# A change to a kernel

A Trainium2 kernel in raw Bass for eight cores. Each change is traced through the code before it is run; then its result is given, and at the end why.

## The inputs

From the reference program:

~~~python
kernel_name = 'mk_recurrent_d1_jaxref_1024_2bf1dd'
~~~

The reference program's inputs, by name, type and shape, before any split over the cores:

~~~text
L0_attn_u: float32 [8, 4096, 1024]
L0_attn_in_proj_w: float32 [4240, 1024]
L0_attn_conv_w: float32 [2176, 4]
L0_attn_conv_b: float32 [2176]
L0_attn_conv_w_bw: float32 [2176, 4]
L0_attn_conv_b_bw: float32 [2176]
L0_attn_dt_bias: float32 [16]
L0_attn_dt_bias_bw: float32 [16]
L0_attn_A_log: float32 [16]
L0_attn_A_b_log: float32 [16]
L0_attn_D: float32 [16]
L0_attn_D_b: float32 [16]
L0_attn_norm_w: float32 [2048]
L0_attn_out_proj_w: float32 [1024, 2048]
L0_ffn_weight: float32 [1024, 1024]
L0_ffn_bias: float32 [1024]
~~~

## The kernel

This version passes the check below. Parts that the changes do not touch are left out, as marked.

~~~python
import numpy as np
import ml_dtypes
from contextlib import ExitStack
import concourse.bass as bass
import concourse.mybir as mybir
from concourse.bass_utils import run_bass_kernel_spmd
F32 = mybir.dt.float32
BF16 = mybir.dt.bfloat16
FP8 = mybir.dt.float8e4
I32 = mybir.dt.int32
AF = mybir.ActivationFunctionType
ALU = mybir.AluOpType
BF = ml_dtypes.bfloat16
D = 1024
L = 4096
DIN = 2048
NH = 16
G = 256
NG = L // G
Q = 128
NC = L // Q
NEG = -1.0e30
EPS = 1e-5
TINY = 1e-30
ENGINES = ("pe", "act", "dve", "pool", "sp")
class Unit:
    def __init__(self, eng, steps, after, us, land, table, slot, turn, rank):
        self.eng, self.steps, self.after = eng, steps, after
        self.us, self.land, self.table, self.slot = us, land, table, slot
        self.turn, self.rank = turn, rank
        self.value = 0
        self.waits = []
        self.seen = {}
def flat(tokens):
    for t in tokens:
        if t is None:
            continue
        if isinstance(t, (list, tuple)):
            yield from flat(t)
        else:
            yield t
class Plan:
    def __init__(self):
        self.units = []
        self.turn = 0
        self.rank = None
    def put(self, eng, steps, after, us, table=None):
        if not isinstance(steps, list):
            steps = [steps]
        rank = self.turn if self.rank is None else self.rank
        land = 0.25 if eng == "pe" else 0.12
        self.units.append(Unit(eng, steps, sorted(set(flat(after))), us, land, table, None,
                               self.turn, rank))
        return len(self.units) - 1
    def dma(self, eng, slot, step, after, kb, us=0.5, rate=180.0, lat=None):
        land = lat or 2.0 + kb / rate
        rank = self.turn if self.rank is None else self.rank
        self.units.append(Unit(eng, [step], sorted(set(flat(after))), us, land, None, slot,
                               self.turn, rank))
        return len(self.units) - 1
    def settle(self, i, know, count):
        u = self.units[i]
        for t in sorted(u.after, key=lambda t: -self.done[t]):
            p = self.units[t]
            name = p.slot or p.eng
            if know.get(name, 0) < p.value:
                if u.eng != "pe" or name != "pe":
                    u.waits.append((name, p.value, p.seen.get("pe", 0)))
                for k, v in p.seen.items():
                    if know.get(k, 0) < v:
# ... lines 71 to 76 left out
    def queues(self):
# ... lines 78 to 88 left out
        free = dict.fromkeys(ENGINES, 0.0)
# ... lines 90 to 96 left out
        for _ in range(n):
# ... lines 98 to 108 left out
            now = [x for x in ready if x[1] <= at]
            def rank(x):
                return self.units[x[0]].rank, x[0]
            pick = min(now, key=rank)
# ... lines 113 to 116 left out
            self.settle(i, know[e], count)
            cost += (0.1 if e == "pe" else 0.06) * len(u.waits)
            if u.table is not None and u.table != table:
                cost += 1.3
# ... lines 121 to 132 left out
    def emit(self, eng, handle, sems, queue):
# ... lines 134 to 139 left out
        for n, u in enumerate(units):
# ... lines 141 to 143 left out
            for k, step in enumerate(u.steps):
# ... lines 145 to 147 left out
                last = step(handle)
            last.then_inc(sems[u.slot or u.eng], 16 if u.slot else 1)
class Ring:
    def __init__(self, name, bufs):
        self.name, self.bufs = name, bufs
        self.free = [[] for _ in bufs]
        self.n = 0
    def take(self):
        i = self.n % len(self.bufs)
        self.n += 1
        return i, self.bufs[i], self.free[i]
    def give(self, i, tokens):
        self.free[i] = list(flat([tokens]))
    def all_free(self):
        return list(flat(self.free))
def pe_us(cols):
    return cols / 2300.0
def act_us(n):
    return 0.18 + n * 0.00083
def dve1(n):
    return 0.16 + n * 0.00104
def dve2(n):
    return 0.16 + n * 0.00052
def dve4(n):
    return 0.16 + n * 0.00027
def pool_us(n):
    return 0.3 + n * 0.0027
def build_consts():
# ... lines 176 to 194 left out
    spl[:, 0::2, 64:128] = np.tile(np.eye(64, dtype=BF), (2, 1))[:, None, :]
    c["c_spl"] = spl
    c["c_ii"] = np.tile(np.eye(64, dtype=BF), (2, 1))
# ... lines 198 to 201 left out
def record(nc, dr, A, PS):
    P = Plan()
    put, dma = P.put, P.dma
    ar = A("ar", [128, 8 * 2320 + 8 * 2048], BF16)
    WX = 0
    WZ = 8 * 2320
    cd = A("cd", [128, 72, 64], BF16)
    ii = A("ii", [128, 64], BF16)
    i128 = A("i128", [128, 128], BF16)
# ... lines 211 to 239 left out
    stmp = A("stmp", [128, 1024], F32)
    yzb = [A(f"yz{i}", [128, DIN], BF16) for i in range(3)]
    sq = A("sq", [128, 1024], BF16)
    rhb = [A(f"rh{i}", [128, DIN], BF16) for i in range(2)]
# ... lines 244 to 259 left out
    WF = 0
# ... lines 261 to 264 left out
    WO = WZ
    PJ = Ring("pj", [ps[:, 0:512], ps[:, 512:1024]])
    CV = Ring("cv", [ps[:, 1024:2048]])
    SC = Ring("sc", [ps[:, 2048:3072], ps[:, 3072:4096]])
    U = Ring("u", ub)
    XT = Ring("xt", xt)
    STG = Ring("stg", stg)
    SBC = Ring("sbc", sbc)
    CVX = Ring("cvx", cvx)
    CVB = Ring("cvb", cvb)
    XTM = Ring("xtm", xtm)
    BTM = Ring("btm", btm)
    SZ = Ring("sz", szb)
    E = Ring("e", eb)
    GC = Ring("gc", gcb)
    GB = Ring("g", gb)
    BW = Ring("bw", bwb)
    ST = Ring("st", stt)
    YZ = Ring("yz", yzb[:2])
    UM = Ring("um", [yzb[2][:].bitcast(F32)])
    RH = Ring("rh", [rhb])
    LTS = Ring("lts", lts)
    SPL = Ring("spl", spl)
    CBM = Ring("cbm", cbm)
    DEC = Ring("dec", dec)
    SMS = Ring("sms", sm)
    W = Ring("w", wb)
    RR = Ring("rr", rr)
    QS = Ring("qs", qs)
    XDN = Ring("xdn", [xdn])
    XDT = Ring("xdt", xdt)
    XN = Ring("xn", [xn])
    SQ = Ring("sq", [sq])
    STMP = Ring("stmp", [stmp])
    SCR = Ring("scr", [dr["scr"][i] for i in range(3)])
    def mm(out, lhsT, rhs, start, stop):
        return lambda e: e.matmul(out, lhsT, rhs, start=start, stop=stop)
    def act(out, in_, func, bias=None, scale=None, accum=None):
        kw = {}
        if bias is not None:
            kw["bias"] = bias
        if scale is not None:
            kw["scale"] = scale
        if accum is not None:
            kw["accum_out"] = accum
        return lambda e: e.activation(out, in_, func, **kw)
    def tt(out, a, b, op):
        return lambda e: e.tensor_tensor(out, a, b, op=op)
    def ts(out, a, s1, op0, s2=None, op1=None):
        if op1 is None:
            return lambda e: e.tensor_scalar(out, a, s1, None, op0=op0)
        return lambda e: e.tensor_scalar(out, a, s1, s2, op0=op0, op1=op1)
    def stt_(out, a, s, b, op0, op1):
        return lambda e: e.scalar_tensor_tensor(out, a, s, b, op0=op0, op1=op1)
    def cp(out, a):
        return lambda e: e.tensor_copy(out, a)
    def go(out, in_, **kw):
        return lambda e: e.dma_start(out=out, in_=in_, **kw)
    t_u0 = []
    for i in range(2):
        t_u0.append(dma("sp", f"u{i}", go(ub[i][:], dr["u"][L - (i + 1) * Q:L - i * Q, :]), [], 512,
                        lat=6.0 + 2 * i))
    k_ii = dma("sp", "k0", go(ii[:], dr["c_ii"]), [], 16, lat=8.0)
    k_cw = dma("sp", "k5", go(cwt[:], dr["cw"][1]), [], 36, lat=9.0)
    k_al = dma("sp", "k8", go(nega[:], dr["alog"][1]), [], 16, lat=10.0)
    k_dtb = dma("sp", "k7", go(dbt[:], dr["dtb"][1]), [], 16, lat=12.0)
    k_tri = dma("sp", "k1", go(tri[:], dr["c_tri"][1]), [], 64, lat=14.0)
    k_onf = dma("sp", "k2", go(onesf[:], dr["c_onesf"]), [], 64, lat=16.0)
    k_cb = dma("sp", "k6", go(cbt[:], dr["cb"][1]), [], 9, lat=18.0)
    k_spl = dma("sp", "k12", go(spl[0][:], dr["c_spl"]), [], 128, lat=20.0)
    SPL.free = [[k_spl]]
    c0 = put("dve", lambda e: e.memset(cst[:, 0:1], EPS), [], 0.1)
    c1 = put("dve", lambda e: e.memset(cst[:, 1:2], 1.0), [], 0.1)
    c2 = put("dve", lambda e: e.memset(cst[:, 2:3], TINY), [], 0.1)
    k_cst = [c0, c1, c2]
    epsb, oneb, tinyb = cst[:, 0:1], cst[:, 1:2], cst[:, 2:3]
    wxb = [ar[:, WX + b * 2048:WX + (b + 1) * 2048].rearrange("p (k m) -> p k m", k=8)
           for b in range(9)]
    wdt = ar[:, WX + 9 * 2048:WX + 9 * 2048 + 128].rearrange("p (k m) -> p k m", k=8)
    wzb = [ar[:, WZ + b * 4096:WZ + (b + 1) * 4096].rearrange("p (k m) -> p k m", k=8)
           for b in range(4)]
    k_wdt = dma("pool", "wdt", go(wdt, dr["wdt"]), [], 64, us=1.0, lat=8.0)
    k_wx = [None] * 9
    for n, b in enumerate((8, 0, 1, 2, 3, 4, 5, 6, 7)):
        k_wx[b] = dma("pool", f"wx{b}", go(wxb[b], dr["wx"][b]), [t_u0[0]], 1024, us=0.6,
                      lat=4.0 + 3.4 * n)
    k_i = dma("sp", "k4", go(i128[:], dr["c_i128"]), [k_wx[2]], 32, lat=6.0)
    k_dv = dma("sp", "k9", go(dvt[:], dr["dvec"][1]), [k_wx[2]], 8, lat=7.0)
    k_rh = [dma("sp", f"k11{i}", go(rhb[i][:], dr["c_rh"][1, i]), [k_wx[4]], 512, lat=9.0)
            for i in range(2)]
    RH.free = [k_rh]
    k_wz = []
    for b in range(4):
        k_wz.append(dma("pool", f"wz{b}", go(wzb[b], dr["wz"][b]), [k_wx[7 - 2 * (b == 0)], k_wz[b - 1:b]],
                        2048, us=0.6, lat=9.5))
    k_on3 = dma("sp", "k3", go(on3[:], dr["c_on3"]), [k_wz[3]], 32)
    k_nw = dma("sp", "k10", go(nwt[:], dr["normw"]), [k_wz[3]], 8)
    k_fb = dma("sp", "k13", go(fbs[:], dr["fb"].rearrange("o (p j) -> (o p) j", p=128)), [k_wz[3]], 4)
    tok = k_fb
    P.rank = 3
    for i in range(3):
        c_ = put("dve", cp(fbh[:, i, :], fbs[:]), [tok], 0.19)
        if i < 2:
            tok = put("dve", tt(fbs[:], fbs[:], fbh[:, i, :], ALU.subtract), [c_], 0.19)
    k_fbd = dma("sp", "k14", go(dr["fbd"].rearrange("i (p j) -> p i j", p=128), fbh[:]), [c_], 6)
    P.rank = None
    def conv_weights(k_cw, after):
        out = []
        for j in range(6):
            sl = slice(j * 12, (j + 1) * 12)
            out.append(put("dve", tt(
                cd[:, sl, :], ii[:].unsqueeze(1).broadcast_to([128, 12, 64]),
                cwt[:, sl].unsqueeze(2).broadcast_to([128, 12, 64]), ALU.mult),
                [k_ii, k_cw, after], dve1(768)))
        return out
    def head_params(k_al, k_dv, after, after_dd):
        a = put("act", act(nega[:], nega[:], AF.Exp), [k_al, after], 0.3, table="exp")
        b = put("dve", ts(nega[:], nega[:], -1.0, ALU.mult), [a], 0.19)
        P.rank = P.turn + 1.5
        dd = put("dve", tt(
            ddiag[:], i128[:].unsqueeze(1).broadcast_to([128, NH, 128]),
            dvt[:].unsqueeze(2).broadcast_to([128, NH, 128]), ALU.mult),
            [k_i, k_dv, after_dd], dve1(2048))
        P.rank = None
        return b, dd
    t_cd = conv_weights(k_cw, [])
    t_nega, t_dd = head_params(k_al, k_dv, [], [])
    t_par = {"cd": t_cd, "cb": k_cb, "dtb": k_dtb, "nega": t_nega, "dd": t_dd, "tri": k_tri}
    def layer_norm(ci, xt_i, xt_buf, xt_free):
        ui, u, ufree = U.take()
        if ci >= NC - 2:
            t_u = t_u0[NC - 1 - ci]
        else:
            t_u = dma("sp", f"u{ui}", go(u[:], dr["u"][ci * Q:(ci + 1) * Q, :]), [ufree], 512)
        bn = bns[:, ui, :]
        a = put("dve", lambda e: e.bn_stats(bn[:, 0:6], u[:, 0:512]), [t_u], dve1(512))
        b = put("dve", lambda e: e.bn_stats(bn[:, 6:12], u[:, 512:1024]), [t_u], dve1(512))
        c = put("dve", lambda e: e.bn_aggr(stats[:, ci, 0:2], bn), [a, b], 0.21)
        d = put("act", act(stats[:, ci, 2:3], stats[:, ci, 1:2], AF.Ln, bias=epsb),
                [c, k_cst], 0.3, table="exp")
        f = put("act", act(stats[:, ci, 2:3], stats[:, ci, 2:3], AF.Exp, scale=-0.5), [d], 0.3,
                table="exp")
        xi, x, xfree = XN.take()
        g = put("dve", ts(x[:], u[:], stats[:, ci, 0:1], ALU.subtract, stats[:, ci, 2:3],
                          ALU.mult), [f, xfree], 0.8)
        half = ci % 2
        h = dma("sp", f"xt{xt_i}{half}", go(
            xt_buf[:, :, half * Q:(half + 1) * Q], x[:].rearrange("p (k f) -> p k f", k=8),
            transpose=True), [g, xt_free], 256, us=1.2, rate=100.0)
        XN.give(xi, [h])
        return h, f, (ci, ui, u, g, c, f)
    def ffn_input(ci, ui, u, t_x, t_m, t_r):
        k = put("pool", ts(u[:], u[:], stats[:, ci, 0:1], ALU.subtract), [t_m, t_x], pool_us(700))
        x, i, t_v, t = quantize(u, [k, t_r], ci)
        U.give(ui, [t_v])
        di, d, dfree = XDT.take()
        h = dma("sp", f"xd{di}", go(d[:], x[:].rearrange("p (k f) -> p k f", k=8),
                                   transpose=True), [t, dfree], 256, us=1.2, rate=100.0)
        XDN.give(i, [h])
        s = dma("sp", f"xds{di}", go(dr["sp_xd"][ci], d[:]), [h], 256)
        XDT.give(di, [s])
        return s
    def decays(g, t_dt, par, prev):
        si, s, sfree = SMS.take()
        dts = dtall[:, 2 * g:2 * g + 2, :].rearrange("p c h -> p (c h)")
        x, nx, e1, l1, dt, ln, aa, b32, cums, cumt = [s[:, j, :] for j in range(10)]
        wx_ = e1
        v1 = put("dve", tt(x, dts, dbt[:], ALU.add), [t_dt, par["dtb"], sfree], 0.19)
        v2 = put("dve", stt_(nx, x, -1.0, x, ALU.mult, ALU.min), [v1], 0.19)
        a1 = put("act", act(e1, nx, AF.Exp), [v2], 0.22, table="exp")
        a2 = put("act", act(l1, e1, AF.Ln, bias=oneb), [a1, k_cst], 0.3, table="exp")
        v3 = put("dve", stt_(dt, x, 0.0, l1, ALU.max, ALU.add), [a2], 0.19)
        a3 = put("act", act(ln, dt, AF.Ln, bias=tinyb), [v3], 0.3, table="exp")
        v4 = put("dve", tt(aa, dt, nega[:], ALU.mult), [v3, par["nega"]], 0.19)
        pi, pj, pfree = prev or CV.take()
        p1 = put("pe", [mm(pj[:, 512:544], tri[:], aa, True, True),
                        mm(pj[:, 544:576], onesf[:], aa, True, True)],
                 [v4, par["tri"], k_onf, pfree], 0.5)
        li, sp, lfree = SPL.take()
# ... lines 444 to 448 left out
        v7 = put("dve", tt(wx_, b32, cumt, ALU.add), [v5], 0.19)
        a4 = put("act", act(w[:], wx_, AF.Exp), [v7, wfree], 0.22, table="exp")
        a5 = put("act", [act(
            sview[:, c, 1, 48:64].rearrange("p (j a) -> p a j", j=2),
            cums[:, c * 16:(c + 1) * 16].rearrange("p (a j) -> p a j", j=2), AF.Exp)
            for c in range(2)],
            [v6, lfree], 0.5, table="exp")
        src, tmp, tok = s[:, 7:9, :], s[:, 0:2, :], [v5, v6]
        for i in range(3):
            dst = sview[:, :, :, i * 16:(i + 1) * 16].rearrange("p c q h -> p q c h")
            src4 = src.rearrange("p q (c h) -> p q c h", c=2)
            parts = put("dve", cp(dst, src4), [tok, lfree], 0.21)
            if i < 2:
                tok = put("dve", tt(tmp.rearrange("p q (c h) -> p q c h", c=2), src4, dst,
                                    ALU.subtract), [parts], 0.22)
                src = tmp
        SMS.give(si, [v4, parts, a4, a5])
        ti, lt, tfree = LTS.take()
        t1 = dma("sp", f"lts{ti}", go(lt[:], sp[:].rearrange("p m f -> p (m f)").rearrange(
            "p (m f) -> p m f", f=128), transpose=True), [parts, a5, tfree], 128, us=1.2,
            rate=100.0)
        SPL.give(li, [t1])
        ri, scr, rfree = SCR.take()
        t2 = dma("sp", f"scw{ri}", go(
            scr.rearrange("c r t -> r c t"),
            lt[0:64, :, :].rearrange("p (c q) t -> p c q t", c=2)[:, :, 1, :]), [t1, rfree], 32,
            rate=27.0)
        hi, rh, hfree = RH.take()
        trh = [dma("sp", f"rh{hi}{a}", go(
            rh[a][48:56, :], scr.rearrange("c (i h) t -> (c i) (h t)", i=4)),
            [t2, hfree], 32, rate=20.0) for a in range(2)]
        gi, gt, gfree = GB.take()
        tg = [dma("sp", f"g{gi}{j}", go(
            gt[j * 64:(j + 1) * 64, :, :],
            scr[:, 48 + 8 * j:56 + 8 * j, :].rearrange("c a t -> c (a t)").unsqueeze(0)
            .broadcast_to([64, 2, 1024])), [t2, gfree], 256, rate=80.0) for j in range(2)]
        SCR.give(ri, [trh, tg])
        return {"lt": lt, "t_lt": t1, "lt_i": ti, "w": w, "w_i": wi, "t_w": a4, "t_scr": t2,
                "rh": (hi, rh, trh), "g": (gi, gt, tg)}
    state = {}
    class Scan:
        def __init__(self, c, dc, cg, xm, bm, z, par, anchor):
            self.c, self.dc, self.cg, self.xg, self.bg = c, dc, cg, xm, bm
            self.z, self.par, self.anchor = z, par, anchor
            self.es, self.ds, self.ys, self.gates, self.sqs, self.ms = [], [], [], [], [], []
        def factors(self):
            c, dc, cg = self.c, self.dc, self.cg
            csl = slice(c * Q, (c + 1) * Q)
            _, gt, tg = dc["g"]
            g3 = gt[:, c, :].rearrange("p (a t) -> p a t", a=8)
            self.cf_i, self.cf, free = GC.take()
            self.v0 = put("dve", tt(
                self.cf[:].rearrange("p (a t) -> p a t", a=8), g3,
                cg["cvb"][:, 1, csl].unsqueeze(1).broadcast_to([128, 8, 128]), ALU.mult),
                [tg, cg["t_cvb"], free], dve2(1024))
            self.de_i, self.de, free = DEC.take()
            self.v0b = put("dve", cp(
                self.de[:].unsqueeze(2), g3[:, :, self.anchor:self.anchor + 1]),
                [tg, free], 0.19)
            self.bw_i, self.bw, free = BW.take()
            self.x0 = put("pool", tt(
                self.bw[:].rearrange("p (h n) -> p h n", h=NH),
                self.bg[:, c, 0:64].unsqueeze(1).broadcast_to([128, NH, 64]),
                dc["w"][:, c * 16:(c + 1) * 16].unsqueeze(2).broadcast_to([128, NH, 64]), ALU.mult),
                [cg["t_bt"], dc["t_w"], free], pool_us(1024))
            self.uses = [self.v0, self.v0b]
        def weights(self, hf):
            c, dc = self.c, self.dc
            _, rh, trh = dc["rh"]
            cb, a0 = self.cg["cb"]
            si, sp, sfree = SC.take()
            steps = []
            for q in range(2):
                o = hf * 1024 + q * 512
                for a in range(2):
                    steps.append(mm(sp[a * 64:(a + 1) * 64, q * 512:(q + 1) * 512],
                                    dc["lt"][:, 2 * c, a * 64:(a + 1) * 64],
                                    rh[a][:, o:o + 512], True, True))
            p1 = put("pe", steps, [dc["t_lt"], trh, sfree], pe_us(1024))
            self.ds.append(p1)
            ei, e, efree = E.take()
            a1 = put("act", act(e[:], sp, AF.Exp), [p1, efree], act_us(1024), table="exp")
            SC.give(si, [a1])
            e3 = e[:].rearrange("p (h t) -> p h t", h=8)
            v1 = put("dve", tt(e3, e3, cb[:, c * Q:(c + 1) * Q].unsqueeze(1)
# ... lines 534 to 538 left out
        def outputs(self, hf):
            c, xg = self.c, self.xg
            if not hf:
                self.yz_i, self.yz, self.yz_free = YZ.take()
                self.rr_i, self.rr, self.rr_free = RR.take()
                self.st = state["buf"], state["tok"], state["i"]
            yz, rr_, st = self.yz, self.rr, self.st[0]
            z, t_z = self.z
            si, sp, sfree = SC.take()
            ei, e, t_e = self.es[hf]
            steps = []
            for a in range(4):
                for j in range(2):
                    h = hf * 8 + 2 * a + j
                    steps.append(mm(sp[:, j * 512 + a * 128:j * 512 + (a + 1) * 128],
                                    e[:, (2 * a + j) * 128:(2 * a + j + 1) * 128],
                                    xg[:, h, c, :], a == 0, False))
            p2 = put("pe", steps, [t_e, self.cg["t_x"], sfree], 0.46)
            E.give(ei, [p2])
            steps = []
# ... lines 559 to 636 left out
    def conv_group(dirn, par, quarters, bc, xm, bm):
        out = []
        xi, xbuf, xfree = xm
        t_x = []
        order = list(range(4))
        bi, bbuf, t_b = bc
        def taps(src, t, n, toks, dst, dtoks):
            ci, banks, cfree = CV.take()
            steps = []
            for i in range(0, n, 2):
                for k in range(4):
                    o = 3 - k if dirn else k + 1
                    for j in range(2):
                        for r in range(2):
                            m = r if j == 0 else 1 - r
                            at = j * 512 + i // 2 * G
                            steps.append(mm(banks[m * 64:(m + 1) * 64, at:at + G],
                                            cd[r * 64:(r + 1) * 64, (t + i + j) * 4 + k, :],
                                            src[r * 64:(r + 1) * 64, i + j, o:o + G],
                                            k == 0, k == 3))
            p = put("pe", steps, [toks, par["cd"][t // 3], par["cd"][(t + n - 1) // 3], cfree],
                    pe_us(n * 2 * G))
            ev = []
            for j in range(n):
                at = j % 2 * 512 + j // 2 * G
                ev.append(put("act", act(dst[:, j, :], banks[:, at:at + G], AF.Silu,
                                         bias=cbt[:, t + j:t + j + 1]), [p, dtoks, par["cb"]],
                              act_us(G) + 0.09, table="silu"))
            CV.give(ci, ev)
            return p, ev
        vi, vb, vfree = CVB.take()
# ... lines 668 to 670 left out
        t_bt = dma("sp", f"btm{bmi}", go(bmb[:], vb[:, 0, :].rearrange("p (c f) -> p c f", c=2),
                                        transpose=True), [toks[0], bmfree], 64, us=1.2)
        bc_used = list(used)
        q_used = []
        for q in order:
# ... lines 676 to 678 left out
            pq = [p]
            t = dma("sp", f"xtm{xi}{q}", go(
                xbuf[:, q * 4:(q + 1) * 4, :, :].rearrange("p h c f -> p (h c) f"),
                vx[:].rearrange("p i t -> p (i t)").rearrange("p (m f) -> p m f", f=128),
                transpose=True), [ev, xfree], 256, us=1.2, rate=100.0)
            CVX.give(vxi, [t])
            t_x.append(t)
            q_used.append(pq)
        pi, pj, pfree = PJ.take()
        p0 = put("pe", [mm(pj[:, c * Q:(c + 1) * Q], vb[:, 0, c * Q:(c + 1) * Q],
                           vb[:, 1, c * Q:(c + 1) * Q], True, True) for c in range(2)],
                 [toks, pfree], pe_us(300))
        mi, cb, mfree = CBM.take()
        a0 = put("act", act(cb[:], pj[:, 0:G], AF.Copy, scale=0.5), [p0, mfree], act_us(G))
        PJ.give(pi, [a0])
        return {"cvb": vb, "cvb_i": vi, "t_cvb": toks, "t_x": t_x, "t_bt": t_bt,
                "cb": (cb, a0), "cb_i": mi, "t_cb": p0,
                "q_used": q_used, "bc_used": bc_used}
    def start_state():
        i, buf, free = ST.take()
        t = put("pool", lambda e: e.memset(buf[:], 0.0), [free], 1.0)
        state["i"], state["buf"], state["tok"] = i, buf, t
    start_state()
    spill = {}
    wf_stores = []
    last_a = {}
    def ffn_weight_tile(m):
        mi, u, mfree = UM.take()
        t_u = dma("sp", "um", go(u, dr["fwt"][m * Q:(m + 1) * Q, :]), [mfree], 512)
        x, i, t_v, t = quantize(u, [t_u], None)
        UM.give(mi, [t_v])
        di, d, dfree = XDT.take()
        h = dma("sp", f"xd{di}", go(d[:], x[:].rearrange("p (k f) -> p k f", k=8),
                                   transpose=True), [t, dfree], 256, us=1.2, rate=100.0)
        XDN.give(i, [h])
        s = dma("sp", f"xds{di}", go(dr["wf"][m], d[:]), [h], 256)
        XDT.give(di, [s])
        wf_stores.append(s)
    v8r = Ring("v8", [v8])
    def quantize(src, toks, ci):
        qi, q, qfree = QS.take()
        mx, sc, s64 = [q[:, j, :] for j in range(3)]
        rq = mx
        s3 = src[:].rearrange("p (b f) -> p b f", b=32)
        a = put("dve", lambda e: e.tensor_reduce(mx.unsqueeze(2), s3, axis=mybir.AxisListType.X,
                                                 op=ALU.max, apply_absolute_value=True),
                [toks, qfree], dve1(1024))
        if ci is None:
            b = put("dve", ts(sc, mx, 1.0 / 7.5, ALU.mult, 1e-30, ALU.max), [a], 0.19)
        else:
            b0 = put("dve", ts(sc, mx, stats[:, ci, 2:3], ALU.mult), [a], 0.19)
            b = put("dve", ts(sc, sc, 1.0 / 7.5, ALU.mult, 1e-30, ALU.max), [b0], 0.19)
        c = put("dve", lambda e: e.reciprocal(rq, sc), [b], 0.35)
        if ci is None:
            d = put("dve", ts(rq, rq, 2.0 ** -6, ALU.mult), [c], 0.19)
        else:
            d = put("dve", ts(rq, rq, stats[:, ci, 2:3], ALU.mult, 2.0 ** -6, ALU.mult), [c], 0.19)
        f = put("dve", ts(s64, sc, 64.0, ALU.mult), [b], 0.19)
        vi, v, vfree = v8r.take()
        g = put("dve", lambda e: e.tensor_tensor(
            v[:].rearrange("p (b f) -> p b f", b=32), s3,
            rq.unsqueeze(2).broadcast_to([128, 32, 32]), op=ALU.mult, saturate=False),
            [d, vfree], dve1(1024))
        xi, x, xfree = XDN.take()
        h = put("pool", tt(x[:].rearrange("p (b f) -> p b f", b=32),
                           v[:].rearrange("p (b f) -> p b f", b=32),
                           s64.unsqueeze(2).broadcast_to([128, 32, 32]), ALU.mult),
                [g, f, xfree], pool_us(1024))
        v8r.give(vi, [h])
        QS.give(qi, [h])
        return x, xi, g, h
    wo_casts = []
    halo = {}
    def a_norm(g):
        xi, xt_, xfree = XT.take()
        hs = [layer_norm(2 * g + c, xi, xt_, xfree) for c in (1, 0)]
        last_a["ln"] = [x[1] for x in hs]
        return {"xt": (xi, xt_, [x[0] for x in hs], []), "um": [x[2] for x in hs],
                "xd": []}
    def a_decays(g, fr):
        xi, xt_, t_xt, xt_use = fr["xt"]
        cv = CV.take()
        di, dp, dfree = cv
        steps = []
        for c in range(2):
            for k in range(8):
                steps.append(mm(dp[:, c * 16:(c + 1) * 16], xt_[:, k, c * Q:(c + 1) * Q],
                                wdt[:, k, :], k == 0, k == 7))
        p = put("pe", steps, [t_xt, k_wdt, dfree], 16 * 0.026)
        xt_use.append(p)
        t_dt = put("dve", cp(dtall[:, 2 * g:2 * g + 2, :].rearrange("p c h -> p (c h)"),
                             dp[:, 0:32]), [p], 0.19)
        fr["dc"] = decays(g, t_dt, t_par, cv)
    def a_front(g, fr):
        xi, xt_, t_xt, xt_use = fr["xt"]
        si, sb_, sfree = SBC.take()
        pi, pj, pfree = PJ.take()
        steps = []
        for j in range(2):
            for k in range(8):
                steps.append(mm(pj[:, j * G:(j + 1) * G], wxb[8][:, k, j * 128:(j + 1) * 128],
                                xt_[:, k, :], k == 0, k == 7))
        p = put("pe", steps, [t_xt, k_wx[8], pfree], pe_us(16 * G))
        xt_use.append(p)
        t_sb = put("act", act(sb_[:, :, 0:G], pj.rearrange("p (j t) -> p j t", j=2), AF.Copy),
                   [p, sfree], act_us(512))
        PJ.give(pi, [t_sb])
        if g == NG - 1:
            t_h = put("pool", lambda e: e.memset(sb_[:, :, G:G + 3], 0.0), [sfree], 0.2)
        else:
            hi, nb, nt, keep = halo["bc"]
            t_h = put("pool", cp(sb_[:, :, G:G + 3], nb[:, :, 0:3]), [nt, sfree], 0.2)
            SBC.give(hi, [keep, t_h])
        sp_bc = dma("sp", f"sbs{si}", go(dr["sp_bc"][:, :, g * G:(g + 1) * G], sb_[:, :, 0:G]),
                    [t_sb], 128)
        bc = (si, sb_, [t_sb, t_h])
        quarters, q_keep, sp_x = [], [], []
        for q in range(4):
            qi, qb, qfree = STG.take()
            evs = []
            for i in range(2):
                b = q * 2 + i
                pi, pj, pfree = PJ.take()
                steps = []
                for j in range(2):
                    for k in range(8):
                        steps.append(mm(pj[:, j * G:(j + 1) * G],
                                        wxb[b][:, k, j * 128:(j + 1) * 128], xt_[:, k, :],
                                        k == 0, k == 7))
                p = put("pe", steps, [t_xt, k_wx[b], pfree], pe_us(16 * G))
                xt_use.append(p)
                a = put("act", act(qb[:, 2 * i:2 * i + 2, 0:G],
                                   pj.rearrange("p (j t) -> p j t", j=2), AF.Copy), [p, qfree],
                        act_us(512))
                PJ.give(pi, [a])
                evs.append(a)
            if g == NG - 1:
                t_h = put("pool", lambda e, qb=qb: e.memset(qb[:, :, G:G + 3], 0.0), [qfree], 0.2)
            else:
                hqi, hb, ht, hk = halo[q]
                t_h = put("pool", cp(qb[:, :, G:G + 3], hb[:, :, 0:3]), [ht, qfree], 0.2)
                STG.give(hqi, [hk, t_h])
            s = dma("sp", f"sxs{qi}", go(dr["sp_x"][:, q * 4:(q + 1) * 4, g * G:(g + 1) * G],
                                         qb[:, :, 0:G]), [evs], 256)
            quarters.append((qb, [evs, t_h]))
            q_keep.append((qi, s))
            halo[q] = (qi, qb, evs, None)
            sp_x.append(s)
        halo["bc"] = (si, sb_, t_sb, None)
        last_a["wx"] = list(xt_use)
        spill[g] = {"x": sp_x, "bc": sp_bc, "z": {}, "y": {}, "xd": fr["xd"]}
        fr.update(quarters=quarters, bc=bc, q_keep=q_keep, z={})
    def a_conv(g, fr):
        xm, bm = XTM.take(), BTM.take()
        cg = conv_group(1, t_par, fr["quarters"], fr["bc"], xm, bm)
        for q in range(4):
            halo[q] = halo[q][:3] + ([cg["q_used"][q], fr["q_keep"][q][1]],)
        halo["bc"] = halo["bc"][:3] + ([cg["bc_used"], spill[g]["bc"]],)
        last_a["cd"] = cg["q_used"], cg["bc_used"], cg["t_cvb"]
        fr.update(xm=xm, bm=bm, cg=cg)
    def a_z(g, fr, c):
        xi, xt_, t_xt, xt_use = fr["xt"]
        zi, z, zfree = SZ.take()
        evs = []
        for nq in range(4):
            pi, pj, pfree = PJ.take()
            steps = [mm(pj, xt_[:, k, c * Q:(c + 1) * Q], wzb[nq][:, k, :], k == 0, k == 7)
                     for k in range(8)]
            p = put("pe", steps, [t_xt[1 - c], k_wz[nq], pfree], pe_us(8 * 512))
            xt_use.append(p)
            a = put("act", act(z[:, nq * 512:(nq + 1) * 512], pj, AF.Silu), [p, zfree],
                    act_us(512), table="silu")
            PJ.give(pi, [a])
            evs.append(a)
        s = dma("sp", f"szs{zi}", go(dr["sp_z"][2 * g + c], z[:]), [evs], 512)
        spill[g]["z"][c] = s
        fr["z"][c] = (zi, z, evs, s)
        if c == 0:
            XT.give(xi, xt_use)
        last_a["wz"] = list(xt_use)
    def free_group(fr, scans):
        dc, cg, xm, bm = fr["dc"], fr["cg"], fr["xm"], fr["bm"]
        XTM.give(xm[0], [[s_.p4, s_.ys] for s_ in scans])
        BTM.give(bm[0], [s_.x0 for s_ in scans])
        CVB.give(cg["cvb_i"], [[s_.ys for s_ in scans], cg["t_bt"], cg["t_cb"]])
        CBM.give(cg["cb_i"], [s_.ms for s_ in scans])
        LTS.give(dc["lt_i"], [[s_.ds for s_ in scans], dc["t_scr"]])
        W.give(dc["w_i"], [s_.x0 for s_ in scans])
        RH.give(dc["rh"][0], [s_.ds for s_ in scans])
        GB.give(dc["g"][0], [s_.uses for s_ in scans])
    def a_scan(g, fr):
        scans = [Scan(c, fr["dc"], fr["cg"], fr["xm"][1], fr["bm"][1], fr["z"][c][1:3], t_par, 0)
                 for c in (1, 0)]
        scan_pair(*scans)
        for sc in scans:
            zi, z, evs, s = fr["z"][sc.c]
            SZ.give(zi, [sc.gates, s])
            t = dma("sp", f"sys{sc.yz_i}", go(dr["sp_y"][2 * g + sc.c], sc.yz[:]), [sc.tok], 512)
            YZ.give(sc.yz_i, [t])
            spill[g]["y"][sc.c] = t
        return scans
    def a_ffn_inputs(g, fr):
        for x in fr["um"]:
            fr["xd"].append(ffn_input(*x))
    fr = {NG - 1: a_norm(NG - 1)}
    P.turn = 1
    a_ffn_inputs(NG - 1, fr[NG - 1])
    P.turn = 0
    a_decays(NG - 1, fr[NG - 1])
    a_front(NG - 1, fr[NG - 1])
    P.turn = 1
    a_conv(NG - 1, fr[NG - 1])
    P.turn = 0
    fr[NG - 2] = a_norm(NG - 2)
    P.turn, P.rank = 2, 0.5
    a_front(NG - 2, fr[NG - 2])
    P.turn, P.rank = 1, None
    for c in (1, 0):
        a_z(NG - 1, fr[NG - 1], c)
    a_ffn_inputs(NG - 2, fr[NG - 2])
    for g in range(NG - 1, -1, -1):
        i = NG - g
        P.turn = 2 * i
        scans = a_scan(g, fr[g])
        free_group(fr[g], scans)
        dc = fr[g]["dc"]
        last_a["scan"] = scans
        if g:
            P.rank = P.turn - 0.5
            a_decays(g - 1, fr[g - 1])
            P.rank = None
            if g < NG - 1:
                a_front(g - 1, fr[g - 1])
        if g > 1:
            fr[g - 2] = a_norm(g - 2)
        P.turn = 2 * i + 1
        if g > 1:
            a_ffn_inputs(g - 2, fr[g - 2])
        if g:
            a_conv(g - 1, fr[g - 1])
            for c in (1, 0):
                a_z(g - 1, fr[g - 1], c)
        if 2 <= i <= 9:
            ffn_weight_tile(i - 2)
        if g == NG - 4:
            for b in range(4):
                wo_casts.append(dma("pool", f"wo{b}", go(dr["wob"][:, b * 4:(b + 1) * 4, :],
                                                         dr["wo"][:, b * 4:(b + 1) * 4, :]),
                                    [k_wz, scans[0].p4, wo_casts[b - 1:b]], 2048, us=1.0,
                                    rate=130.0))
    P.turn = 2 * NG
    for q in range(4):
        STG.give(halo[q][0], [halo[q][3]])
    SBC.give(halo["bc"][0], [halo["bc"][3]])
    YZ.bufs.append(yzb[2])
    YZ.free.append(UM.free[0])
    YZ.n = 2 * NG
    old = last_a["wx"]
    done_dt = [dc["t_w"], dc["t_lt"]]
    k_cw2 = dma("sp", "k5", go(cwt[:], dr["cw"][0]), [t_cd], 36)
    k_cb2 = dma("sp", "k6", go(cbt[:], dr["cb"][0]), [last_a["cd"], t_par["cb"], CV.all_free()], 9)
    k_dtb2 = dma("sp", "k7", go(dbt[:], dr["dtb"][0]), [done_dt], 16)
    k_al2 = dma("sp", "k8", go(nega[:], dr["alog"][0]), [done_dt], 16)
    k_dv2 = dma("sp", "k9", go(dvt[:], dr["dvec"][0]), [t_dd], 8)
    k_tri2 = dma("sp", "k1", go(tri[:], dr["c_tri"][0]), [done_dt], 64)
    k_rh2 = [dma("sp", f"k11{i}", go(rhb[i][64:128, :], dr["c_rh"][0, i, 64:128, :]), [RH.free], 256)
             for i in range(2)]
    RH.free = [k_rh2]
    wfv = ar[:, WF:WF + 8192].rearrange("p (m k f) -> p m k f", m=8, k=8)
    k_wf = dma("sp", "wfl", go(wfv, dr["wf"].rearrange("m p k f -> p m k f")),
# ... lines 949 to 954 left out
    fbt = ar[:, fb_o:fb_o + 1024]
    z_fb = put("pool", lambda e: e.memset(fbt, 0.0), [old], 0.9)
    k_fbt = dma("sp", "k15", go(fbt[0:3, :], dr["fbd"]), [k_fbd, z_fb], 6)
    start_state()
    YT = Ring("yt", [ar[:, yt_o + i * 2048:yt_o + (i + 1) * 2048].rearrange(
        "p (k t) -> p k t", k=16) for i in range(2)])
    YB = Ring("yb", [ar[:, yb_o + i * 2048:yb_o + (i + 1) * 2048] for i in range(1)])
    GF = Ring("gf", [ar[:, gf_o + i * 1024:gf_o + (i + 1) * 1024] for i in range(2)])
    for r in (YT, YB, GF):
        for i in range(len(r.bufs)):
            r.free[i] = [last_a["wx"]]
    XD = Ring("xdl", [xt[i // 2][:].rearrange("p k t -> p (k t)")[
        :, i % 2 * 1024:(i % 2 + 1) * 1024].rearrange("p (k t) -> p k t", k=8) for i in range(4)])
    XD.free = [XT.free[i // 2] for i in range(4)]
    ost.append(ar[:, gf_o + 2048:gf_o + 3072].bitcast(F32))
    OS = Ring("ost", ost)
    OS.free[1] = [last_a["wx"]]
    U.bufs.append(xd2[:].bitcast(F32))
    U.free.append(list(flat([XDN.free[0], XDT.free[0]])))
    U.n = 0
    outs = []
    def ffn_chunk(ci):
        di, xd_, dfree = XD.take()
        h = dma("sp", f"xdl{di}", go(xd_, dr["sp_xd"][ci]),
                [dfree, spill[ci // 2]["xd"][1 - ci % 2]], 256)
        gi, gf, gfree = GF.take()
        evs, ps_ = [], []
        for nh in range(2):
            pi, pj, pfree = PJ.take()
            steps = [mm(pj, xd_[:, k, :], wfv[:, nh * 4:(nh + 1) * 4, k, :], k == 0, False)
                     for k in range(8)]
            steps.append(mm(pj, on3[:], fbt[:, nh * 512:(nh + 1) * 512], False, True))
            p = put("pe", steps, [h, k_wf, k_fbt, k_on3, pfree], pe_us(9 * 512))
            ps_.append(p)
            a = put("act", act(gf[:, nh * 512:(nh + 1) * 512], pj, AF.Silu), [p, gfree],
                    act_us(512), table="silu")
            PJ.give(pi, [a])
            evs.append(a)
        XD.give(di, ps_)
        return {"g": (gi, gf, evs)}
    def b_front(g):
        t0 = g * G
        lo = 3 if g == 0 else 0
        si, sb_, sfree = SBC.take()
        t_sb = dma("sp", f"sbl{si}", go(sb_[:, :, 1 + lo:G + 4],
                                       dr["sp_bc"][:, :, t0 - 3 + lo:t0 + G]),
# ... lines 1001 to 1023 left out
        scans = []
# ... lines 1025 to 1047 left out
        ci = 2 * g + c
        yi, yt, t_yt = sc.yt
        ui, u, ufree = U.take()
        t_u = dma("sp", f"u{ui}", go(u[:], dr["u"][ci * Q:(ci + 1) * Q, :]), [ufree], 512)
# ... lines 1052 to 1074 left out
    PO = Ring("po", [ps[:, 0:512]])
    PF = Ring("pf", [ps[:, 512:1024]])
    PO.free, PF.free = [PJ.free[0]], [PJ.free[1]]
    PJ.bufs, PJ.free, PJ.n = PF.bufs, PF.free, 0
    base = P.turn
    P.rank = base - 0.5
    dcs = {0: decays(0, None, t_par, None)}
    P.rank = None
    P.turn = base + 1
# ... lines 1084 to 1101 left out
        P.turn = base + 2 * g + 2
        front["dc"] = dcs[g]
        scans = b_scan(g, front)
# ... lines 1105 to 1120 left out
def build_nc():
    nc = bass.Bass("TRN2", target_bir_lowering=False)
    dr = {}
    def dram(name, shape, dt, kind):
        dr[name] = nc.dram_tensor(name, shape, dt, kind=kind).ap()
# ... lines 1126 to 1141 left out
    def A(name, shape, dt):
        return nc.sbuf_tensor(name, shape, dt).__enter__()
    def PS(name, shape, dt):
        return nc.psum_tensor(name, shape, dt).__enter__()
# ... lines 1146 to 1148 left out
    with ExitStack() as st:
        sems = {n: st.enter_context(nc.semaphore("s_" + n)) for n in count}
        block = st.enter_context(nc.Block())
        @block.sync
        def _(eng):
            plan.emit("sp", eng, sems, order["sp"])
            for name, value in count.items():
                eng.wait_ge(sems[name], value)
        @block.scalar
        def _(eng):
            plan.emit("act", eng, sems, order["act"])
        @block.vector
        def _(eng):
            plan.emit("dve", eng, sems, order["dve"])
        @block.tensor
        def _(eng):
            plan.emit("pe", eng, sems, order["pe"])
        @block.gpsimd
        def _(eng):
            plan.emit("pool", eng, sems, order["pool"])
    return nc
def both(a, b, shape):
    return np.ascontiguousarray(np.stack([np.broadcast_to(x, shape) for x in (a, b)]))
def lay_out(inputs):
# ... lines 1173 to 1188 left out
    def tiles(x):
        x = x.reshape(x.shape[0], -1)
        x = np.concatenate([x[0:2112], x[2048:2112], x[2112:2176], x[2112:2176]])
        return x.reshape(18, 128, -1)
    def rows(x):
        return x.transpose(1, 0, 2).reshape(128, -1)
    def swapped(x):
        x = x.reshape(9, 2, 2, 64, -1).copy()
        x[:, 1] = x[:, 1, ::-1]
        return x.reshape(18, 128, -1)
# ... lines 1199 to 1201 left out
    out["dtb"] = both(np.tile(f["L0_attn_dt_bias"], 2), np.tile(f["L0_attn_dt_bias_bw"], 2),
                      (128, 32))
    out["alog"] = both(np.tile(f["L0_attn_A_log"], 2), np.tile(f["L0_attn_A_b_log"], 2), (128, 32))
    out["dvec"] = both(f["L0_attn_D"], f["L0_attn_D_b"], (128, 16))
    return {k: np.ascontiguousarray(v) for k, v in out.items()}
def kernel(**inputs):
    nc = build_nc()
    base = lay_out(inputs)
    base.update(build_consts())
    u = np.ascontiguousarray(np.asarray(inputs["L0_attn_u"], np.float32))
    in_maps = []
    for b in range(8):
        m = dict(base)
        m["u"] = u[b]
        in_maps.append(m)
    res = run_bass_kernel_spmd(nc, in_maps, core_ids=list(range(8)))
    return np.stack([res.results[b]["out"] for b in range(8)])
~~~

## The check

Each version is built for the chip and then run in the instruction-level simulator with its race detector on. The run must end, and the outputs must be finite and agree with the reference within bounds. A version can fail by a data race, a semaphore race, a deadlock, NaN or inf, wrong values, a read of memory that it has not written, or a refusal by the build. The simulator fills memory that was never written with NaN and refuses most reads of bytes that still belong to an earlier tile. The race detector takes semaphore waits and drains, with what follows from them, as order. Queue order serves between TensorE's matmuls and transposes, except in the row-tile case below; on another engine it does not order a compute instruction's write after an earlier compute instruction's read, whatever the distance. It also counts as data races, when nothing orders them, two engines on one PSUM bank and 32-partition quadrant, reads included; two matmuls from different row tiles of one tiling mode into one bank and quadrant; and two Pool instructions in which different Q7 cores both read or both write the same 16 partitions, the cores being counted from each operand's start partition. A wait on an engine's compute instruction covers its earlier compute instructions. Most reads of SBUF or PSUM bytes last written under another tensor's name are refused, padding included.

## Change 1, to the kernel above

~~~diff
--- before.py
+++ after.py
@@ -299,6 +299,8 @@
     SCR = Ring("scr", [dr["scr"][i] for i in range(3)])
     def mm(out, lhsT, rhs, start, stop):
         return lambda e: e.matmul(out, lhsT, rhs, start=start, stop=stop)
+    def tr(out, in_, start, stop):
+        return lambda e: e.matmul(out, in_, i128[:], start=start, stop=stop, is_transpose=True)
     def act(out, in_, func, bias=None, scale=None, accum=None):
         kw = {}
         if bias is not None:
@@ -320,10 +322,16 @@
         return lambda e: e.tensor_copy(out, a)
     def go(out, in_, **kw):
         return lambda e: e.dma_start(out=out, in_=in_, **kw)
+    state = {}
+    def start_state():
+        i, buf, free = ST.take()
+        t = put("pool", lambda e: e.memset(buf[:], 0.0), [free], 1.0)
+        state["i"], state["buf"], state["tok"] = i, buf, t
     t_u0 = []
     for i in range(2):
         t_u0.append(dma("sp", f"u{i}", go(ub[i][:], dr["u"][L - (i + 1) * Q:L - i * Q, :]), [], 512,
                         lat=6.0 + 2 * i))
+    k_i = dma("sp", "k4", go(i128[:], dr["c_i128"]), [], 32, lat=8.0)
     k_ii = dma("sp", "k0", go(ii[:], dr["c_ii"]), [], 16, lat=8.0)
     k_cw = dma("sp", "k5", go(cwt[:], dr["cw"][1]), [], 36, lat=9.0)
     k_al = dma("sp", "k8", go(nega[:], dr["alog"][1]), [], 16, lat=10.0)
@@ -333,6 +341,10 @@
     k_cb = dma("sp", "k6", go(cbt[:], dr["cb"][1]), [], 9, lat=18.0)
     k_spl = dma("sp", "k12", go(spl[0][:], dr["c_spl"]), [], 128, lat=20.0)
     SPL.free = [[k_spl]]
+    for i in range(2, 4):
+        t_u0.append(dma("sp", f"uy{i}", go(yzb[i - 2][:].bitcast(F32),
+                                          dr["u"][L - (i + 1) * Q:L - i * Q, :]), [], 512,
+                        lat=10.0 + 2 * i))
     c0 = put("dve", lambda e: e.memset(cst[:, 0:1], EPS), [], 0.1)
     c1 = put("dve", lambda e: e.memset(cst[:, 1:2], 1.0), [], 0.1)
     c2 = put("dve", lambda e: e.memset(cst[:, 2:3], TINY), [], 0.1)
@@ -343,20 +355,20 @@
     wdt = ar[:, WX + 9 * 2048:WX + 9 * 2048 + 128].rearrange("p (k m) -> p k m", k=8)
     wzb = [ar[:, WZ + b * 4096:WZ + (b + 1) * 4096].rearrange("p (k m) -> p k m", k=8)
            for b in range(4)]
+    start_state()
     k_wdt = dma("pool", "wdt", go(wdt, dr["wdt"]), [], 64, us=1.0, lat=8.0)
     k_wx = [None] * 9
     for n, b in enumerate((8, 0, 1, 2, 3, 4, 5, 6, 7)):
-        k_wx[b] = dma("pool", f"wx{b}", go(wxb[b], dr["wx"][b]), [t_u0[0]], 1024, us=0.6,
-                      lat=4.0 + 3.4 * n)
-    k_i = dma("sp", "k4", go(i128[:], dr["c_i128"]), [k_wx[2]], 32, lat=6.0)
+        k_wx[b] = dma("pool", f"wx{b}", go(wxb[b], dr["wx"][b], max_dma_last_dim=2048), [], 1024,
+                      us=1.0, lat=8.0 + 3.2 * n)
     k_dv = dma("sp", "k9", go(dvt[:], dr["dvec"][1]), [k_wx[2]], 8, lat=7.0)
     k_rh = [dma("sp", f"k11{i}", go(rhb[i][:], dr["c_rh"][1, i]), [k_wx[4]], 512, lat=9.0)
             for i in range(2)]
     RH.free = [k_rh]
     k_wz = []
     for b in range(4):
-        k_wz.append(dma("pool", f"wz{b}", go(wzb[b], dr["wz"][b]), [k_wx[7 - 2 * (b == 0)], k_wz[b - 1:b]],
-                        2048, us=0.6, lat=9.5))
+        k_wz.append(dma("pool", f"wz{b}", go(wzb[b], dr["wz"][b], max_dma_last_dim=2048), [], 2048,
+                        us=1.0, lat=33.0 + 7.0 * b))
     k_on3 = dma("sp", "k3", go(on3[:], dr["c_on3"]), [k_wz[3]], 32)
     k_nw = dma("sp", "k10", go(nwt[:], dr["normw"]), [k_wz[3]], 8)
     k_fb = dma("sp", "k13", go(fbs[:], dr["fb"].rearrange("o (p j) -> (o p) j", p=128)), [k_wz[3]], 4)
@@ -391,9 +403,12 @@
     t_nega, t_dd = head_params(k_al, k_dv, [], [])
     t_par = {"cd": t_cd, "cb": k_cb, "dtb": k_dtb, "nega": t_nega, "dd": t_dd, "tri": k_tri}
     def layer_norm(ci, xt_i, xt_buf, xt_free):
-        ui, u, ufree = U.take()
-        if ci >= NC - 2:
+        first = ci >= NC - 4
+        ring = YZ if NC - 4 <= ci < NC - 2 else U
+        ui, u, ufree = ring.take()
+        if first:
             t_u = t_u0[NC - 1 - ci]
+            u = u[:].bitcast(F32)
         else:
             t_u = dma("sp", f"u{ui}", go(u[:], dr["u"][ci * Q:(ci + 1) * Q, :]), [ufree], 512)
         bn = bns[:, ui, :]
@@ -408,15 +423,26 @@
         g = put("dve", ts(x[:], u[:], stats[:, ci, 0:1], ALU.subtract, stats[:, ci, 2:3],
                           ALU.mult), [f, xfree], 0.8)
         half = ci % 2
+        if first:
+            si, sp, sfree = SC.take()
+            tp = sp.bitcast(BF16)[:, 0:D]
+            p = put("pe", [tr(tp[:, k * 128:(k + 1) * 128], x[:, k * 128:(k + 1) * 128], k == 0,
+                              k == 7) for k in range(8)], [g, k_i, sfree], 0.6)
+            XN.give(xi, [p])
+            h = put("act", act(xt_buf[:, :, half * Q:(half + 1) * Q],
+                               tp.rearrange("p (k t) -> p k t", k=8), AF.Copy), [p, xt_free],
+                    act_us(1024))
+            SC.give(si, [h])
+            return h, f, (ci, ring, ui, u, g, c, f)
         h = dma("sp", f"xt{xt_i}{half}", go(
             xt_buf[:, :, half * Q:(half + 1) * Q], x[:].rearrange("p (k f) -> p k f", k=8),
             transpose=True), [g, xt_free], 256, us=1.2, rate=100.0)
         XN.give(xi, [h])
-        return h, f, (ci, ui, u, g, c, f)
-    def ffn_input(ci, ui, u, t_x, t_m, t_r):
+        return h, f, (ci, ring, ui, u, g, c, f)
+    def ffn_input(ci, ring, ui, u, t_x, t_m, t_r):
         k = put("pool", ts(u[:], u[:], stats[:, ci, 0:1], ALU.subtract), [t_m, t_x], pool_us(700))
         x, i, t_v, t = quantize(u, [k, t_r], ci)
-        U.give(ui, [t_v])
+        ring.give(ui, [t_v])
         di, d, dfree = XDT.take()
         h = dma("sp", f"xd{di}", go(d[:], x[:].rearrange("p (k f) -> p k f", k=8),
                                    transpose=True), [t, dfree], 256, us=1.2, rate=100.0)
@@ -485,7 +511,6 @@
         SCR.give(ri, [trh, tg])
         return {"lt": lt, "t_lt": t1, "lt_i": ti, "w": w, "w_i": wi, "t_w": a4, "t_scr": t2,
                 "rh": (hi, rh, trh), "g": (gi, gt, tg)}
-    state = {}
     class Scan:
         def __init__(self, c, dc, cg, xm, bm, z, par, anchor):
             self.c, self.dc, self.cg, self.xg, self.bg = c, dc, cg, xm, bm
@@ -694,17 +719,12 @@
         return {"cvb": vb, "cvb_i": vi, "t_cvb": toks, "t_x": t_x, "t_bt": t_bt,
                 "cb": (cb, a0), "cb_i": mi, "t_cb": p0,
                 "q_used": q_used, "bc_used": bc_used}
-    def start_state():
-        i, buf, free = ST.take()
-        t = put("pool", lambda e: e.memset(buf[:], 0.0), [free], 1.0)
-        state["i"], state["buf"], state["tok"] = i, buf, t
-    start_state()
     spill = {}
     wf_stores = []
     last_a = {}
     def ffn_weight_tile(m):
         mi, u, mfree = UM.take()
-        t_u = dma("sp", "um", go(u, dr["fwt"][m * Q:(m + 1) * Q, :]), [mfree], 512)
+        t_u = dma("sp", "um", go(u, dr["fwt"][m * Q:(m + 1) * Q, :]), [mfree, k_wz], 512)
         x, i, t_v, t = quantize(u, [t_u], None)
         UM.give(mi, [t_v])
         di, d, dfree = XDT.take()
@@ -881,21 +901,20 @@
         for x in fr["um"]:
             fr["xd"].append(ffn_input(*x))
     fr = {NG - 1: a_norm(NG - 1)}
-    P.turn = 1
-    a_ffn_inputs(NG - 1, fr[NG - 1])
-    P.turn = 0
     a_decays(NG - 1, fr[NG - 1])
     a_front(NG - 1, fr[NG - 1])
-    P.turn = 1
-    a_conv(NG - 1, fr[NG - 1])
-    P.turn = 0
     fr[NG - 2] = a_norm(NG - 2)
     P.turn, P.rank = 2, 0.5
     a_front(NG - 2, fr[NG - 2])
     P.turn, P.rank = 1, None
+    a_conv(NG - 1, fr[NG - 1])
+    a_ffn_inputs(NG - 1, fr[NG - 1])
     for c in (1, 0):
         a_z(NG - 1, fr[NG - 1], c)
+    P.rank = 1.2
+    a_conv(NG - 2, fr[NG - 2])
     a_ffn_inputs(NG - 2, fr[NG - 2])
+    P.rank = None
     for g in range(NG - 1, -1, -1):
         i = NG - g
         P.turn = 2 * i
@@ -915,17 +934,18 @@
         if g > 1:
             a_ffn_inputs(g - 2, fr[g - 2])
         if g:
-            a_conv(g - 1, fr[g - 1])
+            if g < NG - 1:
+                a_conv(g - 1, fr[g - 1])
             for c in (1, 0):
                 a_z(g - 1, fr[g - 1], c)
         if 2 <= i <= 9:
             ffn_weight_tile(i - 2)
-        if g == NG - 4:
-            for b in range(4):
-                wo_casts.append(dma("pool", f"wo{b}", go(dr["wob"][:, b * 4:(b + 1) * 4, :],
-                                                         dr["wo"][:, b * 4:(b + 1) * 4, :]),
-                                    [k_wz, scans[0].p4, wo_casts[b - 1:b]], 2048, us=1.0,
-                                    rate=130.0))
+        if i in (4, 7, 10, 13):
+            b = (i - 4) // 3
+            wo_casts.append(dma("pool", f"wo{b}", go(dr["wob"][:, b * 4:(b + 1) * 4, :],
+                                                     dr["wo"][:, b * 4:(b + 1) * 4, :],
+                                                     max_dma_last_dim=2048),
+                                [scans[0].p4], 2048, us=1.0, rate=130.0))
     P.turn = 2 * NG
     for q in range(4):
         STG.give(halo[q][0], [halo[q][3]])
~~~

### Trace

1. The hunks in order.
 - `tr` is added: a PE transpose against `i128`.
 - `state`/`start_state` move earlier; the ST ring's first memset comes sooner on Pool.
 - `k_i` moves to the front without a dependency (slot k4).
 - Two loads `uy2`, `uy3` go into `yzb[0]`, `yzb[1]`, viewed as F32.
 - `k_wx`, `k_wz` lose their waits and gain `max_dma_last_dim`.
 - `layer_norm`: the last four chunks are preloaded, two of them in YZ slots, and go to `xt_buf` through an SC PSUM buffer and an ACT copy.
 - `ffn_input` carries the ring.
 - `ffn_weight_tile` waits for `k_wz`.
 - The prologue is reordered: `a_front(NG-2)` now precedes `a_conv(NG-1)`, and `a_conv(NG-2)` moves ahead of the loop.
 - In the loop, `a_conv` is skipped at g = NG-1, and the `wo` casts are spread over i = 4, 7, 10, 13.

2. Transpose operands. `tp = sp.bitcast(BF16)[:, 0:D]` is 1024 x 2 = 2048 bytes, one bank of the two in an SC buffer. Each of the eight writes covers 128 bf16 elements, an even unit-step run from a 4-byte boundary, which the Trainium skill's PSUM page names as the case where each element lands at its own address. Flag k == 0 clears the bank and the others overwrite. Result: tp[f, k*128+t] = x[t, k*128+f], the indexing that `xt_[:, k, c*Q:(c+1)*Q]` needs. Input and output are both bf16, and `k_i` is awaited, so `i128` is written before use.

3. SC slots. Chunks 31, 30, 29, 28 take SC 0, 1, 0, 1; each is given back with the ACT copy `h`, and the third take waits for the first `h`. The scan starts again at SC 0 and waits for chunk 29's copy. No bank overlap arises here.

4. YZ as an input buffer. Chunk 29 has t_u0 index 31 - 29 = 2, loaded from `u[L-3Q:L-2Q]` into `yzb[0]`; chunk 28 has index 3 and `yzb[1]`. `ffn_input` for both is recorded before the loop and gives each slot with `t_v`, the last DVE read; `YZ.n` is 2, so the first scan takes slot 0 with that token. Afterwards `YZ.n = 2 * NG` is set outright, so 32 % 3 = 2 stays the appended buffer. This closes.

5. Does `bns[:, ui, :]` now collide? Chunks 31 and 29 both use index 0, and chunk 29's `bn_stats` no longer waits for chunk 31's quantize. Chunk 31's `g` on DVE waits for ACT `f`, which waits for `d`, which waits for `c`, the reader of `bns`. Any DVE instruction queued after `g` is therefore ordered. Both have rank 0, `g` has the lower index, and u0 lands well ahead of uy2, so that queue order is expected; the exact lines of `queues` are left out. Not a sure fault.

6. Weight loads. `wxb` and `wzb` are disjoint parts of `ar`, first written here, and readers wait per block (`k_wx[b]`, `k_wz[nq]`). Dropping the chain loses no consumer order in the printed lines. `wo_casts` loses its chain too; the consumers of `wob` are left out. The keywords `max_dma_last_dim` and `is_transpose` cannot be checked in the printed lines.

7. Prologue order and the halo bookkeeping: who now guards the STG slots of group 15? `a_front(15)` ends each quarter with `halo[q] = (qi, qb, evs, None)`; the fourth entry is the keep list. In the old order `a_conv(15)` came next and ran `halo[q] = halo[q][:3] + ([cg["q_used"][q], fr["q_keep"][q][1]],)`, putting in the PE conv reads and the spill DMA `s`. Then `a_front(14)` ran `STG.give(hqi, [hk, t_h])` with a full `hk`.

8. In the new order `a_front(14)` runs while `halo[q][3]` is still None. `hqi, hb, ht, hk = halo[q]` gives hk = None, and `STG.give(hqi, [None, t_h])` passes through `flat`, which skips None. Group 15's four STG slots are therefore freed by `t_h` alone, a Pool copy of three columns. `halo[q]` is then replaced by group 14's entry, so `a_conv(15)` writes group 15's keep list onto group 14's entry, and `a_conv(14)` overwrites that with group 14's own list. Group 14 and later groups come out right; group 15's keep list is lost for good. The same happens to `halo["bc"]`: `SBC.give(hi, [keep, t_h])` with keep = None loses `bc_used` and the `sbs` store.

9. Can the loss be harmless? The STG buffer count is left out, but 16 groups take 64 slots, and 64 buffers of at least 4 x 259 x 2 = 2072 bytes would need over 130 KB beside the 69,888-byte `ar`, so slots are reused. The next taker of such a slot, for instance `a_front(13)` if there are eight, writes `qb[:, 2*i:2*i+2, 0:G]` on ACT after `[p, qfree]` with qfree = `t_h`.

10. Does another path order that write after the readers? For the conv taps, PE order may help: if the taps of group 15 stand before `p` in the PE queue, the wait on `p` covers them. For the spill DMA `s` (slot `sxs{qi}`, reading `qb[:, :, 0:G]`) it does not. Its completion is signalled on its own semaphore. The printed holders of `s` are `q_keep`, whose use was dropped, and `spill[15]["x"]`, read back in the second sweep, far later. `t_h` waits only for `ht`, the evacuations, and for its own slot. A later store on the same slot waits only for `evs`, which are the overwriting writes themselves, so even a wait on slot reuse would not order it. Issue order on the SP queue is not completion, as the Trainium skill's DMA page states.

11. So the ACT write into group 15's old STG slot and the DMA's read of those bytes have no order. A race detector based on waits reports this whatever the real timing. The `sb_` slot loses its `sbs` store from the keep list in the same way. If STG had fewer than eight buffers, the reuse would come already within `a_front(14)`, with the conv reads exposed as well.

12. Moving `a_conv(14)` ahead also takes XTM, BTM, CVB and CBM a second time before `free_group` of group 15 has given anything. With two buffers each this holds; with one, the free list would be empty and a further write-after-read would be open. Their counts are left out, so this stays only possible.

13. Weighing: the transposes, the YZ reuse and the preload hold up. The lost keep lists follow from printed lines, do not depend on the schedule, and leave the spill store's read unordered against a later ACT write. The forecast is a data race on an STG or SBC staging buffer; finite wrong values would be only a second consequence.

Verdict before the run: it fails with a data race (chance of passing: 6 in 100).

### Result

The version failed with a data race.

~~~text
RaceCondition: Single-core race (core 0)
READ(stg0) without proper synchronization with prior op WRITE(stg0) which is Pool instruction #31, but this READ is only synchronized with Pool instructions through #30.
Prior Instruction I-22663 :  PL TensorCopy out=[dt.bfloat16@stg0_set+256:[[1056, 128], [264, 4], [1, 3]]] in=[dt.bfloat16@stg1_set:[[1056, 128], [264, 4], [1, 3]]]  update:S[s_pool]++1
Current Instruction I-8136 :  PE Matmult out=[dt.float32@ps_set+1024:[[4096, 64], [1, 256]]] in=[dt.bfloat16@stg0_set+3:[[1056, 64], [1, 256]], dt.bfloat16@cd_set:[[4608, 64], [1, 64]]] start_tensor_calc=True stop_tensor_calc=False tile_size=(64, 64) tile_position=(0, 0) 
~~~

## Trying a fix

Steps 8 and 11 found it. Copying `stg1` into `stg0`, at a shift of four slots per group, implies five buffers: Pool #31 is `a_front(14)`, quarter 1; PE I-8136 is `a_conv(15)`, quarter 0. Recording `a_conv(15)` first restores both keep lists, STG and SBC.

~~~diff
--- before.py
+++ after.py
@@ -905,8 +905,9 @@
     a_front(NG - 1, fr[NG - 1])
     fr[NG - 2] = a_norm(NG - 2)
+    P.turn = 1
+    a_conv(NG - 1, fr[NG - 1])
     P.turn, P.rank = 2, 0.5
     a_front(NG - 2, fr[NG - 2])
     P.turn, P.rank = 1, None
-    a_conv(NG - 1, fr[NG - 1])
     a_ffn_inputs(NG - 1, fr[NG - 1])
     for c in (1, 0):
~~~

With `a_conv(15)` recorded first, `a_front(14)` takes `stg0` only after the conv reads and the spill store, as in the passing kernel; the SBC slot follows. The preload, the transposes and the early `a_conv(14)` stay. The main risk is that early conv: it needs second XTM, BTM, CVB and CBM buffers, whose counts are left out. The shared `bns` slots and the new schedule could also hide a fault. Passing is more likely than not. Chance of passing: 66 in 100.

The patched version passed the check.

The pass confirms the recording order. The copy's four-slot shift bears out five buffers. Group 13's quarter 2 also copies `stg1` to `stg0`, but that copy waits for the taps of `a_conv(14)`, which follow those of `a_conv(15)` through the single `CV` buffer, so the reported pair is `a_front(14)` against `a_conv(15)`. The patch cures the fault, though it was not run on a chip. It gives up only recording `a_front(14)` ahead of `a_conv(15)`. The SBC slot is mended alongside, not tested alone.

## Why change 1 failed

The rule comes from the code: `Ring.give` replaces a slot's free list and `take` hands it to the next writer, so by that `take` the list must cover every reader of the old data, by its own token or by one ordered after it, unless another wait orders the reader. A reader recorded after that `take` cannot be in the list. Before the change, `a_conv(NG - 1)` was recorded ahead of `a_front(NG - 2)`, so `hk` held the PE reads and the store. A chip is exposed too (not run): the Trainium skill's overview page says engines synchronize only through semaphores, and none orders this pair.

The trace in hindsight. Steps 7 and 8 decided it, and step 11's branch for fewer than eight buffers is the real one. The pair step 11 puts first, ACT write against spill store, is not the reported one, Pool halo copy against PE tap; no run tests it alone.

Step 2 is false in "Flag k == 0 clears the bank and the others overwrite": the page it names says a 2-byte transpose clears the bits whatever its flag. The data come out the same.

Step 9 is right that slots are reused, but its proof is short: its two printed sizes sum to 202,496 bytes, under 208 KiB, so they alone do not prove reuse.

Step 12's doubt rested on left-out buffer counts; the patched version keeps the early `a_conv(NG - 2)` and passes.

To carry over. When recorded calls are reordered around a buffer ring, check that by the next `take` of each slot the list given back covers every reader of the old data, by its own token or by one ordered after it, or that another wait orders that reader; here a `None` keep entry was silently dropped by `flat`.
